# A change to a kernel

A Trainium2 kernel in raw Bass. Each change is traced through the code before it is run; then its result is given, and at the end why.

## The inputs

From the reference program:

~~~python
kernel_name = 'mk_xattn_ffn_d1_seqx_r8_822f3d'
~~~

The reference program's inputs, by name, type and shape:

~~~text
x: float32 [16, 128, 256]
ctx_2048: float32 [16, 128, 256]
L0_xattn_ssm_kernel: float32 [16, 256]
L0_xattn_D: float32 [16]
L0_ffn_w_gate: float32 [256, 8]
L0_ffn_W1: float32 [8, 256, 128]
L0_ffn_b1: float32 [8, 128]
L0_ffn_W2: float32 [8, 128, 256]
L0_ffn_b2: float32 [8, 256]
~~~

## The kernel

This version passes the check below. Parts that the changes do not touch are left out, as marked.

~~~python
from contextlib import ExitStack
import concourse.bass as bass
from concourse import mybir
B, HD, L = 16, 128, 256
H, DH = 16, 8
E, I = 8, 128
P = 128
GB = 4
G = B // GB
NC = L // P
CB = NC * GB
TOK = GB * P
ND = DH // 2 + 1
NPAIR = ND * DH
W = DH + ND - 1
HS = 2
STEPS = H // HS
HALF = H // 2
RING = 4
ZW = 72
EPS = 1e-5
EULER = 2.718281828459045
def block_kernel(nc, x, k_src, toep_src, d_src, wgate, w1, b1t, w2, b2, out):
    F32 = mybir.dt.float32
    F32R = mybir.dt.float32r
    ALU = mybir.AluOpType
    ACT = mybir.ActivationFunctionType
    AX = mybir.AxisListType.X
    ctx = ExitStack()
    with ctx:
        def sb(name, shape, dt=F32):
            return ctx.enter_context(nc.sbuf_tensor(name, shape, dt))
        def pb(name):
            return ctx.enter_context(nc.psum_tensor(name, [P, 512], F32))
        def sem(name):
            return ctx.enter_context(nc.semaphore(name))
        toep = sb("toep", [P, H, L])
        w1h = sb("w1h", [P, NC, E, I], F32R)
        w1l = sb("w1l", [P, NC, E, I], F32R)
        w2h = sb("w2h", [P, E, L], F32R)
        w2l = sb("w2l", [P, E, L], F32R)
        wg_sb = sb("wg_sb", [P, NC, E])
        wgh = sb("wgh", [P, NC, E], F32R)
        wgl = sb("wgl", [P, NC, E], F32R)
        b1_sb = sb("b1_sb", [P, E])
        b2_sb = sb("b2_sb", [2 * E, L])
        b2h = sb("b2h", [2 * E, L], F32R)
        b2l = sb("b2l", [2 * E, L], F32R)
        d_sb = sb("d_sb", [P, H])
        ident = sb("ident", [P, P])
# ... lines 51 to 56 left out
        x_sb = sb("x_sb", [P, B, L])
# ... lines 58 to 71 left out
        xn2 = sb("xn2", [P, GB, L])
# ... lines 73 to 86 left out
        first = sb("first", [P, GB])
# ... lines 88 to 97 left out
        comb2 = sb("comb2", [P, GB, 2 * E])
        cT = sb("cT", [2 * E, TOK], F32R)
        hg = sb("hg", [P, RING, TOK])
        hw = sb("hw", [P, RING, TOK])
        hh = sb("hh", [P, E, TOK], F32R)
        hl = sb("hl", [P, E, TOK], F32R)
        w1_raw = hw[:].rearrange("p r (e i) -> p (r e) i", i=I).rearrange("p (c e) i -> p c e i", c=NC)
        w2_raw = hg[:].rearrange("p r (e l) -> p (r e) l", l=L)
        y_ps = [pb(f"y_ps{i}") for i in range(2)]
        m1_ps = [pb(f"m1_ps{i}") for i in range(2)]
        ob_ps = [pb(f"ob_ps{i}") for i in range(2)]
        tr_ps = [pb(f"tr_ps{i}") for i in range(2)]
        down_ps = m1_ps + ob_ps
        x0_in = sem("x0_in")
        x_in = sem("x_in")
        kx_in = [sem(f"kx_in{i}") for i in range(2)]
        toep_in = [sem(f"toep_in{i}") for i in range(4)]
        d_in = sem("d_in")
        w_in = sem("w_in")
        stored = sem("stored")
        fill_ok = sem("fill_ok")
        consts = sem("consts")
        toep_mul = sem("toep_mul")
        toep_ok = sem("toep_ok")
        high_ok = sem("high_ok")
        low_ok = sem("low_ok")
        pick_ok = sem("pick_ok")
        moments1 = sem("moments1")
        rstd1 = sem("rstd1")
# ... lines 127 to 132 left out
        z_ok = sem("z_ok")
# ... lines 134 to 155 left out
        m1_ok = sem("m1_ok")
        gelu_ok = sem("gelu_ok")
        cb_ok = sem("cb_ok")
        hw_ok = sem("hw_ok")
        hh_ok = sem("hh_ok")
        hl_ok = sem("hl_ok")
        m2_ok = sem("m2_ok")
        out_ok = sem("out_ok")
        MOMENTS = 5
        PARTS = 4
        ROUTE_MAX, ROUTE_SECOND, ROUTE_PAIR = 2, 8, 16
        ROUTE = 25
        def after(eng, s, value):
            if not isinstance(value, int) or value > 0:
                eng.wait_ge(s, value)
        def batches(g, first, n):
            return bass.ds(g * GB + first, n)
        toep_rows = H // len(toep_in)
        block = ctx.enter_context(nc.Block())
        @block.sync
        def _(sp):
            def load_k(g, i):
                hs = slice(i * HALF, (i + 1) * HALF)
                src = k_src[bass.ds(g, 1), :, hs].rearrange("g p h n -> p (g h) n")
                sp.dma_start(kx[:, hs].rearrange("p h c b w -> p h (c b w)"), src).then_inc(kx_in[i], 16)
            def next_k(g):
                for i in range(2):
                    sp.wait_ge(kv_ok, g * STEPS + (i + 1) * (STEPS // 2))
                    load_k(g + 1, i)
            def store(n):
                for t in range(GB):
                    sp.wait_ge(out_ok, n * GB + t + 1)
                    sp.dma_start(out[batches(n, t, 1)].rearrange("b p l -> p b l"),
                                 x_sb[:, batches(n, t, 1), :]).then_inc(stored, 16)
            load_k(0, 0)
            sp.dma_start(x_sb[:, 0:GB, :], x[0:GB].rearrange("b p l -> p b l")).then_inc(x0_in, 16)
            sp.dma_start(d_sb[:], d_src).then_inc(d_in, 16)
            for i, s in enumerate(toep_in):
                h0 = i * toep_rows
                sp.dma_start(toep[:, h0:h0 + toep_rows, :], toep_src[:, h0:h0 + toep_rows, :]).then_inc(s, 16)
                if i == 0:
                    load_k(0, 1)
            sp.dma_start(x_sb[:, GB:B, :], x[GB:B].rearrange("b p l -> p b l")).then_inc(x_in, 16)
            for c in range(NC):
                sp.dma_start(w1_raw[:, c], w1[:, c * P:(c + 1) * P].rearrange("e p i -> p e i")).then_inc(w_in, 16)
            sp.dma_start(w2_raw[:], w2.rearrange("e i l -> i e l")).then_inc(w_in, 16)
            sp.dma_start(wg_sb[:], wgate.rearrange("(c p) e -> p c e", p=P)).then_inc(w_in, 16)
            sp.dma_start(b1_sb[:], b1t).then_inc(w_in, 16)
            sp.dma_start(b2_sb[0:E, :], b2).then_inc(w_in, 16)
            sp.dma_start(b2_sb[E:2 * E, :], b2).then_inc(w_in, 16)
            next_k(0)
            with nc.sync.Fori(1, G - 1) as g:
                next_k(g)
                store(g - 1)
            store(G - 2)
            store(G - 1)
            sp.wait_ge(stored, 16 * B)
        WEIGHTS = 7 * 16
        @block.tensor
        def _(pe):
            def product(o, parts, start, stop):
                (ah, al), (bh, bl) = parts
                nc.tensor.matmul(o, ah, bh, start=start, stop=False)
                nc.tensor.matmul(o, ah, bl, start=False, stop=False)
                return nc.tensor.matmul(o, al, bh, start=False, stop=stop)
            def inputs_T(n):
                after(pe, lT_ok, n - 1)
                after(pe, cT_ok, n - 1)
                pe.wait_ge(xn_ok, (n + 1) * GB)
                for c in range(NC):
                    for b in range(GB):
                        t = nc.tensor.transpose(tr_ps[c][:, b * P:(b + 1) * P],
                                                xn[:, b, c * P:(c + 1) * P], ident[:])
                    t.then_inc(xnT_ps, 1)
            def convolve(g, s, first=False):
                pe.wait_ge(kv_ok, g * STEPS + s + 1)
                for hh in range(HS):
                    h = s * HS + hh
                    if first and h % toep_rows == 0:
                        pe.wait_ge(toep_ok, h // toep_rows + 1)
                    after(pe, z_ok, g * H + h - 1)
                    yp, k = y_ps[h % 2], kv[:, s % RING, hh, :]
                    n = GB * NPAIR
                    nc.tensor.matmul(yp[:, 0:2 * n], toep[:, h, 0:P], k, start=True, stop=False)
                    nc.tensor.matmul(yp[:, n:2 * n], toep[:, h, P:2 * P], k[:, 0:n],
                                     start=False, stop=True).then_inc(y_ok, 1)
            def up(n, e):
                if e >= 2:
                    pe.wait_ge(gelu_ok, n * E + e - 1)
                else:
                    after(pe, out_ok, (n - 1) * GB + e + 1)
                for c in range(NC):
                    t = product(m1_ps[e % 2][:], ((w1h[:, c, e, :], w1l[:, c, e, :]), (xh[:, c, :], xl[:, c, :])),
                                c == 0, c == NC - 1)
                t.then_inc(m1_ok, 1)
            def combine_T(n):
                pe.wait_ge(route, (n + 1) * ROUTE)
                for t in range(GB):
                    last = nc.tensor.transpose(tr_ps[1][0:2 * E, t * P:(t + 1) * P], comb2[:, t, :], ident[:])
                last.then_inc(cT_ps, 1)
            def spread(n, e):
                if e == 0:
                    pe.wait_ge(cT_ok, n + 1)
                if e >= 2:
                    pe.wait_ge(hw_ok, n * E + e - 1)
                else:
                    after(pe, out_ok, n * GB + e - 1)
                nc.tensor.matmul(ob_ps[e % 2][:], pickr[:, e, :], cT[:], start=True, stop=True).then_inc(cb_ok, 1)
            def down(n, t, experts=range(E)):
                first, last = experts[0] == 0, experts[-1] == E - 1
                if first:
                    if t < 2:
                        pe.wait_ge(gelu_ok, n * E + 7 + t)
                    else:
                        pe.wait_ge(hw_ok, n * E + 5 + t)
                o = down_ps[t][:, 0:L]
                tok = slice(t * P, (t + 1) * P)
                for e in experts:
                    if t == 0:
                        pe.wait_ge(hl_ok, n * E + e + 1)
                    product(o, ((hh[:, e, tok], hl[:, e, tok]), (w2h[:, e, :], w2l[:, e, :])), e == 0, False)
                if last:
                    nc.tensor.matmul(o, cT[:, tok], b2h[:], start=False, stop=False)
                    nc.tensor.matmul(o, cT[:, tok], b2l[:], start=False, stop=True).then_inc(m2_ok, 1)
            def attention_T(g, nxt):
                pe.wait_ge(o_ok, (g + 1) * STEPS)
                for p in range(2):
                    if p == 0 and nxt:
                        pe.wait_ge(qx_ok[1], (g + 2) * NC)
                    for bb in range(2):
                        for c in range(NC):
                            t = nc.tensor.transpose(tr_ps[p][:, bb * L + c * P:bb * L + (c + 1) * P],
                                                    o_sb[:, c * GB + 2 * p + bb, :], ident[:])
                    t.then_inc(oT_ps, 1)
            def normed_T(g):
                pe.wait_ge(xn2_ok, (g + 1) * GB)
                for c in range(NC):
                    for b in range(GB):
                        t = nc.tensor.transpose(tr_ps[c][:, b * P:(b + 1) * P],
                                                xn2[:, b, c * P:(c + 1) * P], ident[:])
                    t.then_inc(x2T_ps, 1)
            def logits_T(g):
                pe.wait_ge(xl_ok, (g + 1) * NC)
                for c in range(NC):
                    m = product(tr_ps[0][0:E, :], ((wgh[:, c, :], wgl[:, c, :]), (xh[:, c, :], xl[:, c, :])),
                                c == 0, c == NC - 1)
                m.then_inc(lT_ps, 1)
            def logits(g):
                pe.wait_ge(lT_ok, g + 1)
                for t in range(GB):
                    m = nc.tensor.matmul(tr_ps[1][:, t * E:(t + 1) * E], lT[:, t * P:(t + 1) * P], ident[0:E, 0:E],
                                         start=True, stop=True)
                m.then_inc(logit_ps, 1)
            def iteration(t, prev, tail, nxt):
# ... lines 310 to 324 left out
                    spread(n, 5)
                    up(n, 7)
                if tail and nxt:
                    inputs_T(t + 1)
                if nxt:
                    convolve(t + 1, 0, not tail)
                if tail:
                    attention_T(t, nxt)
                if prev:
                    spread(n, 6)
                    spread(n, 7)
                if nxt:
                    convolve(t + 1, 1, not tail)
                if prev:
                    down(n, 0, range(0, 6))
                    down(n, 1, range(0, 6))
                    down(n, 2, range(0, 6))
                if tail:
                    normed_T(t)
                if prev:
                    down(n, 0, range(6, E))
                    down(n, 1, range(6, E))
                if tail:
                    if not prev:
                        pe.wait_ge(high_ok, PARTS)
                        pe.wait_ge(low_ok, PARTS)
                        pe.wait_ge(pick_ok, 1)
                    logits_T(t)
                if nxt:
                    convolve(t + 1, 2, not tail)
                if prev:
                    down(n, 2, range(6, E))
                if tail:
                    logits(t)
                if prev:
                    down(n, 3)
                if nxt:
                    convolve(t + 1, 3, not tail)
                if tail:
                    up(t, 0)
                    up(t, 1)
                    combine_T(t)
                    spread(t, 0)
                if nxt:
                    convolve(t + 1, 4, not tail)
                if tail:
                    up(t, 2)
                    spread(t, 1)
                if nxt:
                    convolve(t + 1, 5, not tail)
            pe.wait_ge(consts, 1)
            inputs_T(0)
            iteration(-1, False, False, True)
            iteration(0, False, True, True)
            with nc.tensor.Fori(1, G - 1) as t:
                iteration(t, True, True, True)
            iteration(G - 1, True, True, False)
            iteration(G, True, False, False)
        @block.scalar
        def _(act):
            def inputs(n, i):
                after(act, z_ok, (n - 1) * H + (i + 1) * HALF)
                hs = slice(i * HALF, (i + 1) * HALF)
                for c in range(NC):
                    act.wait_ge(xnT_ps, n * NC + c + 1)
                    src = tr_ps[c][:].rearrange("p (b h i) -> p b h i", b=GB, h=H)[:, :, hs, :]
                    d = qx[:, hs, c, :, :].rearrange("p h b w -> p b h w")
                    nc.scalar.copy(d[:, :, :, 0:DH], src)
                    nc.scalar.copy(d[:, :, :, DH:W], src[:, :, :, 0:W - DH]).then_inc(qx_ok[i], 1)
            def norm(g, dst, rs, sh, shift, done):
                act.wait_ge(shift, g + 1)
                for b in range(GB):
                    nc.scalar.activation(dst[:, b, :], x_sb[:, batches(g, b, 1), :].rearrange("p b l -> p (b l)"),
                                         ACT.Identity, bias=sh[:, b:b + 1], scale=rs[:, b:b + 1]).then_inc(done, 1)
            def norm1(n):
                after(act, xnT_ps, n * NC)
                norm(n, xn, rs1, sh1, shift1, xn_ok)
            def normed(g):
                after(act, x2T_ps, g * NC)
                norm(g, xn2, rs2, sh2, shift2, xn2_ok)
                after(act, m1_ok, g * E)
                for c in range(NC):
                    act.wait_ge(x2T_ps, g * NC + c + 1)
                    nc.scalar.copy(xh[:, c, :], tr_ps[c][:]).then_inc(xh_ok, 1)
                act.wait_ge(lT_ps, g + 1)
                nc.scalar.copy(lT[:], tr_ps[0][0:E, :]).then_inc(lT_ok, 1)
            def gelu(n, e):
                act.wait_ge(m1_ok, n * E + e + 1)
                if e >= RING:
                    act.wait_ge(hw_ok, n * E + e - RING + 1)
                nc.scalar.activation(hg[:, e % RING, :], m1_ps[e % 2][:], ACT.Gelu,
                                     bias=b1_sb[:, e:e + 1], scale=1.0).then_inc(gelu_ok, 1)
            def high(n, e):
                act.wait_ge(hw_ok, n * E + e + 1)
                nc.scalar.copy(hh[:, e, :], hw[:, e % RING, :]).then_inc(hh_ok, 1)
            def combine(n):
                act.wait_ge(cT_ps, n + 1)
                nc.scalar.copy(cT[:], tr_ps[1][0:2 * E, :]).then_inc(cT_ok, 1)
            def router(n):
                act.wait_ge(route, n * ROUTE + 2)
                nc.scalar.activation(lexp[:], lsub[:], ACT.Exp).then_inc(lexp_ok, 1)
            def iteration(t, prev, tail, nxt):
                n = t - 1
                if prev:
                    gelu(n, 4)
                    gelu(n, 5)
                    high(n, 2)
                if nxt:
                    norm1(t + 1)
                if prev:
                    high(n, 3)
                if nxt:
                    inputs(t + 1, 0)
                if prev:
                    gelu(n, 6)
                    gelu(n, 7)
                if nxt:
                    inputs(t + 1, 1)
                if prev:
                    for e in range(4, E):
                        high(n, e)
                if tail:
                    normed(t)
                    router(t)
                    gelu(t, 0)
                    gelu(t, 1)
                    combine(t)
                    gelu(t, 2)
                    gelu(t, 3)
                    high(t, 0)
                    high(t, 1)
            norm1(0)
            inputs(0, 0)
            inputs(0, 1)
            act.wait_ge(w_in, WEIGHTS)
            for dst, src in ((w1h, w1_raw), (w2h, w2_raw), (wgh, wg_sb[:]), (b2h, b2_sb[:])):
                nc.scalar.copy(dst[:], src).then_inc(high_ok, 1)
            iteration(0, False, True, True)
            with nc.scalar.Fori(1, G - 1) as t:
                iteration(t, True, True, True)
            iteration(G - 1, True, True, False)
            iteration(G, True, False, False)
        @block.vector
        def _(dve):
            def norm(g, st, mo, moments):
                k = [0]
                def step(ins):
                    k[0] += 1
                    ins.then_inc(moments, 1)
                    if k[0] < MOMENTS:
                        dve.wait_ge(moments, g * MOMENTS + k[0])
                for b in range(GB):
                    last = nc.vector.bn_stats(st[:, b, :], x_sb[:, batches(g, b, 1), :].rearrange("p b l -> p (b l)"))
                step(last)
                nc.vector.tensor_tensor(mo[:, 0], st[:, :, 1], st[:, :, 4], ALU.add)
                nc.vector.tensor_tensor(mo[:, 1], st[:, :, 1], st[:, :, 4], ALU.subtract)
                step(nc.vector.tensor_tensor(mo[:, 2], st[:, :, 2], st[:, :, 5], ALU.add))
                nc.vector.tensor_scalar(mo[:, 3], mo[:, 0], -0.5, None, ALU.mult)
                step(nc.vector.scalar_tensor_tensor(mo[:, 4], mo[:, 1], L / 4, mo[:, 1], ALU.mult, ALU.mult))
                step(nc.vector.tensor_tensor(mo[:, 5], mo[:, 4], mo[:, 2], ALU.add))
                step(nc.vector.tensor_scalar(mo[:, 6], mo[:, 5], 1 / L, EPS, ALU.mult, ALU.add))
                assert k[0] == MOMENTS
            def norm1(n):
                norm(n, st1, mo1, moments1)
            def norm2(g):
                norm(g, st2, mo2, moments2)
            def times_q(g, h):
                s, hh_ = h // HS, h % HS
                if h % HALF == 0:
                    dve.wait_ge(qx_ok[h // HALF], (g + 1) * NC)
                if hh_ == 0:
                    after(dve, o_ok, g * STEPS + s - RING + 1)
                dve.wait_ge(y_ok, g * H + h + 1)
                yv = y_ps[h % 2][:, 0:CB * NPAIR].rearrange("p (c d i) -> p c d i", c=CB, d=ND)
                q = qx[:, h, :, :, :].rearrange("p c b w -> p (c b) w")
# ... lines 500 to 505 left out
                mirror = rows[:, :, lo:lo + (ND - 2) * (DH + 1)].rearrange(
                    "p c (d i) -> p c d i", d=ND - 2)[:, :, :, 0:DH]
                nc.vector.tensor_tensor(mirror, yv[:, :, 1:ND - 1, :], q_near, ALU.mult).then_inc(z_ok, 1)
            def fold(g, s, k):
                if k == 0:
                    dve.wait_ge(z_ok, g * H + (s + 1) * HS)
                else:
                    dve.wait_ge(fold1, g * STEPS + s + 1)
                n = 32 >> k
                zz = z[:, s % RING].rearrange("p h c w -> p (h c) w")
                nc.vector.tensor_tensor(zz[:, :, 0:n], zz[:, :, 0:n], zz[:, :, n:2 * n],
                                        ALU.add).then_inc((fold1, fold2)[k], 1)
            def attend(g, s):
                for k in range(HS):
                    times_q(g, s * HS + k)
                    if s:
                        fold(g, s - 1, k)
            def attend_rest(g):
                for k in range(2):
                    fold(g, STEPS - 1, k)
            def residual(g):
                for p in range(2):
                    dve.wait_ge(oT_ps, g * 2 + p + 1)
                    xs = x_sb[:, batches(g, 2 * p, 2), :]
                    nc.vector.tensor_tensor(xs, xs, tr_ps[p][:].rearrange("p (b l) -> p b l", b=2),
                                            ALU.add).then_inc(x2_ok, 1)
            def stepper(n, done):
                k = [done]
                def step(ins, wait=True):
                    k[0] += 1
                    ins.then_inc(route, 1)
                    if wait:
                        dve.wait_ge(route, n * ROUTE + k[0])
                    return k[0]
                return step
            def wide(ap):
                return bass.AP(tensor=ap.tensor, offset=ap.offset, ap=[*ap.ap[:2], [0, E]])
            def router_max(n):
                step = stepper(n, 0)
                lg = tr_ps[1][:, 0:GB * E].rearrange("p (t e) -> p t e", t=GB)
                dve.wait_ge(logit_ps, n + 1)
                step(nc.vector.reduce_max(lmax[:], lg, AX))
                done = step(nc.vector.tensor_tensor(lsub[:], lg, wide(lmax[:]), ALU.subtract), wait=False)
                assert done == ROUTE_MAX
            def router_top(n):
                step = stepper(n, ROUTE_MAX)
                def first_of(found, oh):
                    step(nc.vector.tensor_tensor(eqr[:], found, rank_sb[:], ALU.mult))
                    step(nc.vector.reduce_max(first[:], eqr[:], AX))
                    step(nc.vector.tensor_tensor(oh, rank_sb[:], wide(first[:]), ALU.is_equal))
                dve.wait_ge(route, n * ROUTE + ROUTE_MAX)
                step(nc.vector.tensor_scalar(eq[:], lsub[:], 0.0, None, ALU.is_equal))
                first_of(eq[:], oh1[:])
# ... lines 559 to 562 left out
                first_of(eq[:], oh2[:])
                dve.wait_ge(lexp_ok, n + 1)
                step(nc.vector.reduce_sum(lsum[:], lexp[:], AX))
                step(nc.vector.reciprocal(lrec[:], lsum[:]))
                dve.wait_ge(exp2_ok, n + 1)
                step(nc.vector.tensor_tensor(raw2[:], exp2[:], lrec[:], ALU.mult))
                done = step(nc.vector.tensor_tensor(tdif[:], raw2[:], lrec[:], ALU.subtract), wait=False)
                assert done == ROUTE_PAIR
            def router_combine(n):
                step = stepper(n, ROUTE_PAIR)
                dve.wait_ge(texp_ok, n + 1)
                step(nc.vector.tensor_scalar(tden[:], texp[:], 1.0, None, ALU.add))
                step(nc.vector.reciprocal(tw[:, :, 0], tden[:]))
                step(nc.vector.tensor_tensor(tw[:, :, 1], texp[:], tw[:, :, 0], ALU.mult))
                step(nc.vector.tensor_tensor(oh1w[:], oh1[:], wide(tw[:, :, 0]), ALU.mult), wait=False)
                step(nc.vector.tensor_tensor(oh2w[:], oh2[:], wide(tw[:, :, 1]), ALU.mult))
                step(nc.vector.tensor_tensor(comb[:], oh1w[:], oh2w[:], ALU.add))
                step(nc.vector.tensor_copy(combh[:], comb[:]))
                step(nc.vector.tensor_copy(comb2[:, :, 0:E], combh[:].bitcast(F32)), wait=False)
                done = step(nc.vector.tensor_tensor(comb2[:, :, E:2 * E], comb[:], combh[:].bitcast(F32),
                                                    ALU.subtract), wait=False)
                assert done == ROUTE
            def weigh(n, e):
                dve.wait_ge(gelu_ok, n * E + e + 1)
                dve.wait_ge(cb_ok, n * E + e + 1)
                if e >= RING:
                    dve.wait_ge(hh_ok, n * E + e - RING + 1)
                    dve.wait_ge(hl_ok, n * E + e - RING + 1)
                nc.vector.tensor_tensor(hw[:, e % RING, :], hg[:, e % RING, :], ob_ps[e % 2][:],
                                        ALU.mult).then_inc(hw_ok, 1)
            def lows(g):
                for c in range(NC):
                    dve.wait_ge(xh_ok, g * NC + c + 1)
                    nc.vector.tensor_tensor(xl[:, c, :], tr_ps[c][:], xh[:, c, :].bitcast(F32),
                                            ALU.subtract).then_inc(xl_ok, 1)
            def finish(n, t):
                dve.wait_ge(m2_ok, n * GB + t + 1)
                xs = x_sb[:, batches(n, t, 1), :].rearrange("p b l -> p (b l)")
                nc.vector.tensor_tensor(xs, xs, down_ps[t][:, 0:L], ALU.add).then_inc(out_ok, 1)
            def iteration(t, prev, tail, nxt):
                n = t - 1
                if tail:
                    if nxt:
                        norm1(t + 1)
                    attend(t, 6)
                if prev:
                    weigh(n, 2)
                    weigh(n, 3)
                if tail:
                    attend(t, 7)
                    attend_rest(t)
                if prev:
                    weigh(n, 4)
                    weigh(n, 5)
                if nxt:
                    attend(t + 1, 0)
                if tail:
                    residual(t)
                    dve.wait_ge(x2_ok, (t + 1) * 2)
                if prev:
                    weigh(n, 6)
                if tail:
                    norm2(t)
                if prev:
                    weigh(n, 7)
                if nxt:
                    attend(t + 1, 1)
                if tail:
                    lows(t)
                if nxt:
                    attend(t + 1, 2)
                if prev:
                    finish(n, 0)
                if tail:
                    router_max(t)
                    router_top(t)
                if prev:
                    finish(n, 1)
                    finish(n, 2)
                if tail:
                    router_combine(t)
                if prev:
                    finish(n, 3)
                if nxt:
                    attend(t + 1, 3)
                if tail:
                    weigh(t, 0)
                if nxt:
                    attend(t + 1, 4)
                if tail:
                    weigh(t, 1)
                if nxt:
                    attend(t + 1, 5)
            nc.vector.memset(z[:, :, :, :, NPAIR:ZW], 0.0)
            dve.wait_ge(x0_in, 16)
            norm1(0)
            dve.wait_ge(consts, 1)
            dve.wait_ge(d_in, 16)
            idb = bass.AP(tensor=ident, offset=0, ap=[[P, P], [0, H], [1, P]])
            diag = xn2[:].rearrange("p b l -> p (b l)")
            toep_heads = toep_rows
            for i, s in enumerate(toep_in):
                dwide = bass.AP(tensor=d_sb, offset=i * toep_rows, ap=[[H, P], [1, toep_rows], [0, P]])
                d1 = diag[:, (i % 2) * toep_rows * P:(i % 2 + 1) * toep_rows * P].rearrange("p (h l) -> p h l", l=P)
                idb = bass.AP(tensor=ident, offset=0, ap=[[P, P], [0, toep_rows], [1, P]])
                nc.vector.tensor_tensor(d1, idb, dwide, ALU.mult).then_inc(toep_mul, 1)
                dve.wait_ge(toep_mul, i + 1)
                dve.wait_ge(s, 16)
                hs = slice(i * toep_rows, (i + 1) * toep_rows)
                nc.vector.tensor_tensor(toep[:, hs, 0:P], toep[:, hs, 0:P], d1, ALU.add).then_inc(toep_ok, 1)
            iteration(-1, False, False, True)
            weights = [(w1l, w1_raw, w1h), (w2l, w2_raw, w2h), (wgl, wg_sb[:], wgh), (b2l, b2_sb[:], b2h)]
            for i, (low, full, high) in enumerate(weights):
                dve.wait_ge(high_ok, i + 1)
                nc.vector.tensor_tensor(low[:], full, high[:].bitcast(F32), ALU.subtract).then_inc(low_ok, 1)
            dve.wait_ge(consts, 2)
            nc.vector.tensor_copy(pickr[:], pick[:]).then_inc(pick_ok, 1)
            dve.wait_ge(x_in, 16)
            iteration(0, False, True, True)
            with nc.vector.Fori(1, G - 1) as t:
                iteration(t, True, True, True)
            iteration(G - 1, True, True, False)
            iteration(G, True, False, False)
        @block.gpsimd
        def _(pool):
            def rstd(g, mo, rs, sh, moments, rstd_, shift):
                pool.wait_ge(moments, (g + 1) * MOMENTS)
                nc.gpsimd.tensor_tensor(rs[:], mo[:, 6], half[:], ALU.pow).then_inc(rstd_, 1)
                pool.wait_ge(rstd_, g + 1)
                nc.gpsimd.tensor_tensor(sh[:], mo[:, 3], rs[:], ALU.mult).then_inc(shift, 1)
            def rstd_1(n):
                rstd(n, mo1, rs1, sh1, moments1, rstd1, shift1)
            def rstd_2(g):
                rstd(g, mo2, rs2, sh2, moments2, rstd2, shift2)
            def pairs(g, s):
                if s % (STEPS // 2) == 0:
                    pool.wait_ge(kx_in[s * HS // HALF], (g + 1) * 16)
                after(pool, y_ok, g * H + (s - RING + 1) * HS)
                k = kx[:, s * HS:(s + 1) * HS].rearrange("p h c b w -> p (h c b) w")
                near = bass.AP(tensor=k.tensor, offset=k.offset, ap=[*k.ap[:2], [0, ND], [1, DH]])
                far = bass.AP(tensor=k.tensor, offset=k.offset, ap=[*k.ap[:2], [1, ND], [1, DH]])
                dst = kv[:, s % RING].rearrange("p h (c d i) -> p (h c) d i", d=ND, i=DH)
                nc.gpsimd.tensor_tensor(dst, near, far, ALU.mult).then_inc(kv_ok, 1)
            def folds(g, s):
                zz = z[:, s % RING].rearrange("p h c w -> p (h c) w")
                n = g * STEPS + s + 1
                pool.wait_ge(fold2, n)
                nc.gpsimd.tensor_tensor(zz[:, :, 0:8], zz[:, :, 0:8], zz[:, :, 8:16], ALU.add).then_inc(fold3, 1)
                pool.wait_ge(fold3, n)
                if s == 0:
                    after(pool, oT_ps, g * 2)
                dst = o_sb[:, :, s * HS * DH:(s + 1) * HS * DH].rearrange("p c (h j) -> p h c j", h=HS)
                zh = z[:, s % RING]
                nc.gpsimd.tensor_tensor(dst, zh[:, :, :, 0:8], zh[:, :, :, 64:72], ALU.add).then_inc(o_ok, 1)
            def low(n, e):
                pool.wait_ge(hh_ok, n * E + e + 1)
                nc.gpsimd.tensor_tensor(hl[:, e, :], hw[:, e % RING, :], hh[:, e, :].bitcast(F32),
                                        ALU.subtract).then_inc(hl_ok, 1)
            def second_exp(n):
                pool.wait_ge(route, n * ROUTE + ROUTE_SECOND)
                nc.gpsimd.tensor_tensor(exp2[:], euler[:], second[:], ALU.pow).then_inc(exp2_ok, 1)
            def pair_exp(n):
                pool.wait_ge(route, n * ROUTE + ROUTE_PAIR)
                nc.gpsimd.tensor_tensor(texp[:], euler[:], tdif[:], ALU.pow).then_inc(texp_ok, 1)
            def iteration(t, prev, tail, nxt):
                n = t - 1
                if tail and nxt:
                    rstd_1(t + 1)
                if prev:
                    low(n, 1)
                    low(n, 2)
                if tail:
                    folds(t, 5)
                    if nxt:
                        pairs(t + 1, 0)
                if prev:
                    low(n, 3)
                if tail:
                    folds(t, 6)
                    folds(t, 7)
                    if nxt:
                        pairs(t + 1, 1)
                if prev:
                    low(n, 4)
                    low(n, 5)
                if nxt:
                    pairs(t + 1, 2)
                if tail:
                    rstd_2(t)
                if prev:
                    low(n, 6)
                    low(n, 7)
                if nxt:
                    pairs(t + 1, 3)
                    folds(t + 1, 0)
                    pairs(t + 1, 4)
                    folds(t + 1, 1)
                if tail:
                    second_exp(t)
                    pair_exp(t)
                if nxt:
                    pairs(t + 1, 5)
                    folds(t + 1, 2)
                    pairs(t + 1, 6)
                    folds(t + 1, 3)
                if tail:
                    low(t, 0)
                if nxt:
                    pairs(t + 1, 7)
                    folds(t + 1, 4)
            nc.gpsimd.memset(half[:], -0.5)
            nc.gpsimd.memset(euler[:], EULER)
            nc.gpsimd.memset(ones[:], 1.0).then_inc(fill_ok, 1)
            pool.wait_ge(fill_ok, 1)
            nc.gpsimd.affine_select(ident[:], ones[:], [[-1, P]], compare_op=ALU.is_equal, fill=0.0,
                                    base=0, channel_multiplier=1).then_inc(consts, 1)
            rstd_1(0)
            for s in range(2):
                pairs(0, s)
            nc.gpsimd.iota(rank_sb[:], [[0, GB], [-1, E]], base=E, channel_multiplier=0,
                           allow_small_or_imprecise_dtypes=True)
            nc.gpsimd.memset(pick[:], 0.0).then_inc(fill_ok, 1)
            for r in range(2):
                pool.wait_ge(fill_ok, 2 + r)
                nc.gpsimd.affine_select(pick[:], pick[:], [[-1, E], [0, P]], compare_op=ALU.not_equal, fill=1.0,
                                        base=-r * E, channel_multiplier=1).then_inc((fill_ok, consts)[r], 1)
            iteration(-1, False, False, True)
            iteration(0, False, True, True)
# ... lines 791 to 794 left out
def kernel(x, ctx_2048, L0_xattn_ssm_kernel, L0_xattn_D, L0_ffn_w_gate, L0_ffn_W1, L0_ffn_b1, L0_ffn_W2, L0_ffn_b2):
# ... lines 796 to 814 left out
    args = [nc.dram_tensor(name, a.shape, mybir.dt.from_np(a.dtype), kind="ExternalInput").ap()
            for name, a in arrays.items()]
    out = nc.dram_tensor("out", (B, HD, L), mybir.dt.float32, kind="ExternalOutput").ap()
# ... lines 818 to 821 left out
~~~

## The check

Each version is built for the chip and then run in the instruction-level simulator with its race detector on. The run must end, and the outputs must be finite and agree with the reference within bounds. A version can fail by a data race, a semaphore race, a deadlock, NaN or inf, wrong values, a read of memory that it has not written, or a refusal by the build. The simulator fills memory that was never written with NaN and refuses most reads of bytes that still belong to an earlier tile. The race detector takes semaphore waits and drains, with what follows from them, as order. Queue order serves between TensorE's matmuls and transposes, except in the row-tile case below; on another engine it does not order a compute instruction's write after an earlier compute instruction's read, whatever the distance. It also counts as data races, when nothing orders them, two engines on one PSUM bank and 32-partition quadrant, reads included; two matmuls from different row tiles of one tiling mode into one bank and quadrant; and two Pool instructions in which different Q7 cores both read or both write the same 16 partitions, the cores being counted from each operand's start partition. A wait on an engine's compute instruction covers its earlier compute instructions. Most reads of SBUF or PSUM bytes last written under another tensor's name are refused, padding included.

## Change 1, to the kernel above

~~~diff
--- before.py
+++ after.py
@@ -101,6 +101,7 @@
         hw = sb("hw", [P, RING, TOK])
         hh = sb("hh", [P, E, TOK], F32R)
         hl = sb("hl", [P, E, TOK], F32R)
+        diag = hg[:].rearrange("p r (q l) -> p (r q) l", l=P)
         w1_raw = hw[:].rearrange("p r (e i) -> p (r e) i", i=I).rearrange("p (c e) i -> p c e i", c=NC)
         w2_raw = hg[:].rearrange("p r (e l) -> p (r e) l", l=L)
         y_ps = [pb(f"y_ps{i}") for i in range(2)]
@@ -108,6 +109,7 @@
         ob_ps = [pb(f"ob_ps{i}") for i in range(2)]
         tr_ps = [pb(f"tr_ps{i}") for i in range(2)]
         down_ps = m1_ps + ob_ps
+        last_ps = y_ps + tr_ps
         x0_in = sem("x0_in")
         x_in = sem("x_in")
         kx_in = [sem(f"kx_in{i}") for i in range(2)]
@@ -117,7 +119,7 @@
         stored = sem("stored")
         fill_ok = sem("fill_ok")
         consts = sem("consts")
-        toep_mul = sem("toep_mul")
+        diag_ok = sem("diag_ok")
         toep_ok = sem("toep_ok")
         high_ok = sem("high_ok")
         low_ok = sem("low_ok")
@@ -159,10 +161,12 @@
         hw_ok = sem("hw_ok")
         hh_ok = sem("hh_ok")
         hl_ok = sem("hl_ok")
+        hl2_ok = sem("hl2_ok")
         m2_ok = sem("m2_ok")
         out_ok = sem("out_ok")
         MOMENTS = 5
         PARTS = 4
+        LOW_POOL = 5
         ROUTE_MAX, ROUTE_SECOND, ROUTE_PAIR = 2, 8, 16
         ROUTE = 25
         def after(eng, s, value):
@@ -187,9 +191,9 @@
                     sp.wait_ge(out_ok, n * GB + t + 1)
                     sp.dma_start(out[batches(n, t, 1)].rearrange("b p l -> p b l"),
                                  x_sb[:, batches(n, t, 1), :]).then_inc(stored, 16)
+            sp.dma_start(d_sb[:], d_src).then_inc(d_in, 16)
+            sp.dma_start(x_sb[:, 0:GB, :], x[0:GB].rearrange("b p l -> p b l")).then_inc(x0_in, 16)
             load_k(0, 0)
-            sp.dma_start(x_sb[:, 0:GB, :], x[0:GB].rearrange("b p l -> p b l")).then_inc(x0_in, 16)
-            sp.dma_start(d_sb[:], d_src).then_inc(d_in, 16)
             for i, s in enumerate(toep_in):
                 h0 = i * toep_rows
                 sp.dma_start(toep[:, h0:h0 + toep_rows, :], toep_src[:, h0:h0 + toep_rows, :]).then_inc(s, 16)
@@ -198,6 +202,7 @@
             sp.dma_start(x_sb[:, GB:B, :], x[GB:B].rearrange("b p l -> p b l")).then_inc(x_in, 16)
             for c in range(NC):
                 sp.dma_start(w1_raw[:, c], w1[:, c * P:(c + 1) * P].rearrange("e p i -> p e i")).then_inc(w_in, 16)
+            sp.wait_ge(toep_ok, len(toep_in))
             sp.dma_start(w2_raw[:], w2.rearrange("e i l -> i e l")).then_inc(w_in, 16)
             sp.dma_start(wg_sb[:], wgate.rearrange("(c p) e -> p c e", p=P)).then_inc(w_in, 16)
             sp.dma_start(b1_sb[:], b1t).then_inc(w_in, 16)
@@ -261,22 +266,29 @@
                 else:
                     after(pe, out_ok, n * GB + e - 1)
                 nc.tensor.matmul(ob_ps[e % 2][:], pickr[:, e, :], cT[:], start=True, stop=True).then_inc(cb_ok, 1)
-            def down(n, t, experts=range(E)):
-                first, last = experts[0] == 0, experts[-1] == E - 1
-                if first:
-                    if t < 2:
+            def outputs(n, t, experts, last=False):
+                if experts[0] == 0:
+                    if last:
+                        if t == 0:
+                            pe.wait_ge(z_ok, (n + 1) * H)
+                    elif t < 2:
                         pe.wait_ge(gelu_ok, n * E + 7 + t)
                     else:
                         pe.wait_ge(hw_ok, n * E + 5 + t)
-                o = down_ps[t][:, 0:L]
+                o = (last_ps if last else down_ps)[t][:, 0:L]
                 tok = slice(t * P, (t + 1) * P)
                 for e in experts:
-                    if t == 0:
-                        pe.wait_ge(hl_ok, n * E + e + 1)
+                    if t == 0 and e < LOW_POOL:
+                        pe.wait_ge(hl_ok, n * LOW_POOL + e + 1)
+                    elif t == 0:
+                        pe.wait_ge(hl2_ok, n * (E - LOW_POOL) + e - LOW_POOL + 1)
                     product(o, ((hh[:, e, tok], hl[:, e, tok]), (w2h[:, e, :], w2l[:, e, :])), e == 0, False)
-                if last:
+                if experts[-1] == E - 1:
                     nc.tensor.matmul(o, cT[:, tok], b2h[:], start=False, stop=False)
                     nc.tensor.matmul(o, cT[:, tok], b2l[:], start=False, stop=True).then_inc(m2_ok, 1)
+            def down(n, experts, last=False):
+                for t in range(GB):
+                    outputs(n, t, experts, last)
             def attention_T(g, nxt):
                 pe.wait_ge(o_ok, (g + 1) * STEPS)
                 for p in range(2):
@@ -328,6 +340,8 @@
                     inputs_T(t + 1)
                 if nxt:
                     convolve(t + 1, 0, not tail)
+                    if not tail:
+                        inputs_T(t + 1)
                 if tail:
                     attention_T(t, nxt)
                 if prev:
@@ -336,50 +350,58 @@
                 if nxt:
                     convolve(t + 1, 1, not tail)
                 if prev:
-                    down(n, 0, range(0, 6))
-                    down(n, 1, range(0, 6))
-                    down(n, 2, range(0, 6))
+                    down(n, range(LOW_POOL))
                 if tail:
                     normed_T(t)
                 if prev:
-                    down(n, 0, range(6, E))
-                    down(n, 1, range(6, E))
+                    outputs(n, 0, range(LOW_POOL, E))
+                    outputs(n, 1, range(LOW_POOL, E))
                 if tail:
                     if not prev:
                         pe.wait_ge(high_ok, PARTS)
+                        pe.wait_ge(low_ok, 1)
+                    logits_T(t)
+                if nxt:
+                    convolve(t + 1, 2, not tail)
+                if prev:
+                    outputs(n, 2, range(LOW_POOL, E))
+                if tail:
+                    logits(t)
+                if prev:
+                    outputs(n, 3, range(LOW_POOL, E))
+                if nxt:
+                    convolve(t + 1, 3, not tail)
+                if tail:
+                    if not prev:
                         pe.wait_ge(low_ok, PARTS)
                         pe.wait_ge(pick_ok, 1)
-                    logits_T(t)
-                if nxt:
-                    convolve(t + 1, 2, not tail)
-                if prev:
-                    down(n, 2, range(6, E))
-                if tail:
-                    logits(t)
-                if prev:
-                    down(n, 3)
-                if nxt:
-                    convolve(t + 1, 3, not tail)
-                if tail:
                     up(t, 0)
                     up(t, 1)
                     combine_T(t)
+                    up(t, 2)
                     spread(t, 0)
                 if nxt:
                     convolve(t + 1, 4, not tail)
                 if tail:
-                    up(t, 2)
                     spread(t, 1)
                 if nxt:
                     convolve(t + 1, 5, not tail)
+            def last_group(n):
+                up(n, 3)
+                spread(n, 2)
+                for e in range(4, E):
+                    up(n, e)
+                    spread(n, e - 1)
+                    down(n, range(e - 4, e - 3), True)
+                spread(n, E - 1)
+                down(n, range(E - 4, E), True)
             pe.wait_ge(consts, 1)
-            inputs_T(0)
             iteration(-1, False, False, True)
             iteration(0, False, True, True)
             with nc.tensor.Fori(1, G - 1) as t:
                 iteration(t, True, True, True)
             iteration(G - 1, True, True, False)
-            iteration(G, True, False, False)
+            last_group(G - 1)
         @block.scalar
         def _(act):
             def inputs(n, i):
@@ -446,24 +468,30 @@
                 if tail:
                     normed(t)
                     router(t)
+                    if not prev:
+                        act.wait_ge(low_ok, PARTS)
                     gelu(t, 0)
                     gelu(t, 1)
                     combine(t)
                     gelu(t, 2)
+                    high(t, 0)
                     gelu(t, 3)
-                    high(t, 0)
                     high(t, 1)
             norm1(0)
             inputs(0, 0)
             inputs(0, 1)
             act.wait_ge(w_in, WEIGHTS)
-            for dst, src in ((w1h, w1_raw), (w2h, w2_raw), (wgh, wg_sb[:]), (b2h, b2_sb[:])):
+            for dst, src in ((wgh, wg_sb[:]), (w1h, w1_raw), (w2h, w2_raw), (b2h, b2_sb[:])):
                 nc.scalar.copy(dst[:], src).then_inc(high_ok, 1)
             iteration(0, False, True, True)
             with nc.scalar.Fori(1, G - 1) as t:
                 iteration(t, True, True, True)
             iteration(G - 1, True, True, False)
-            iteration(G, True, False, False)
+            for e in range(4, E):
+                gelu(G - 1, e)
+                high(G - 1, e - 2)
+            high(G - 1, E - 2)
+            high(G - 1, E - 1)
         @block.vector
         def _(dve):
             def norm(g, st, mo, moments):
@@ -587,18 +615,27 @@
                 dve.wait_ge(cb_ok, n * E + e + 1)
                 if e >= RING:
                     dve.wait_ge(hh_ok, n * E + e - RING + 1)
-                    dve.wait_ge(hl_ok, n * E + e - RING + 1)
+                    dve.wait_ge(hl_ok, n * LOW_POOL + e - RING + 1)
                 nc.vector.tensor_tensor(hw[:, e % RING, :], hg[:, e % RING, :], ob_ps[e % 2][:],
                                         ALU.mult).then_inc(hw_ok, 1)
+            def low(n, e):
+                dve.wait_ge(hh_ok, n * E + e + 1)
+                nc.vector.tensor_tensor(hl[:, e, :], hw[:, e % RING, :], hh[:, e, :].bitcast(F32),
+                                        ALU.subtract).then_inc(hl2_ok, 1)
+            def weight_low(i):
+                part, full, high = ((wgl, wg_sb[:], wgh), (w1l, w1_raw, w1h), (w2l, w2_raw, w2h),
+                                    (b2l, b2_sb[:], b2h))[i]
+                dve.wait_ge(high_ok, i + 1)
+                nc.vector.tensor_tensor(part[:], full, high[:].bitcast(F32), ALU.subtract).then_inc(low_ok, 1)
             def lows(g):
                 for c in range(NC):
                     dve.wait_ge(xh_ok, g * NC + c + 1)
                     nc.vector.tensor_tensor(xl[:, c, :], tr_ps[c][:], xh[:, c, :].bitcast(F32),
                                             ALU.subtract).then_inc(xl_ok, 1)
-            def finish(n, t):
+            def finish(n, t, last=False):
                 dve.wait_ge(m2_ok, n * GB + t + 1)
                 xs = x_sb[:, batches(n, t, 1), :].rearrange("p b l -> p (b l)")
-                nc.vector.tensor_tensor(xs, xs, down_ps[t][:, 0:L], ALU.add).then_inc(out_ok, 1)
+                nc.vector.tensor_tensor(xs, xs, (last_ps if last else down_ps)[t][:, 0:L], ALU.add).then_inc(out_ok, 1)
             def iteration(t, prev, tail, nxt):
                 n = t - 1
                 if tail:
@@ -627,8 +664,17 @@
                     weigh(n, 7)
                 if nxt:
                     attend(t + 1, 1)
+                if prev:
+                    for e in range(LOW_POOL, E):
+                        low(n, e)
+                elif tail:
+                    weight_low(0)
+                    weight_low(1)
                 if tail:
                     lows(t)
+                    if not prev:
+                        weight_low(2)
+                        weight_low(3)
                 if nxt:
                     attend(t + 1, 2)
                 if prev:
@@ -656,25 +702,12 @@
             nc.vector.memset(z[:, :, :, :, NPAIR:ZW], 0.0)
             dve.wait_ge(x0_in, 16)
             norm1(0)
-            dve.wait_ge(consts, 1)
-            dve.wait_ge(d_in, 16)
-            idb = bass.AP(tensor=ident, offset=0, ap=[[P, P], [0, H], [1, P]])
-            diag = xn2[:].rearrange("p b l -> p (b l)")
-            toep_heads = toep_rows
             for i, s in enumerate(toep_in):
-                dwide = bass.AP(tensor=d_sb, offset=i * toep_rows, ap=[[H, P], [1, toep_rows], [0, P]])
-                d1 = diag[:, (i % 2) * toep_rows * P:(i % 2 + 1) * toep_rows * P].rearrange("p (h l) -> p h l", l=P)
-                idb = bass.AP(tensor=ident, offset=0, ap=[[P, P], [0, toep_rows], [1, P]])
-                nc.vector.tensor_tensor(d1, idb, dwide, ALU.mult).then_inc(toep_mul, 1)
-                dve.wait_ge(toep_mul, i + 1)
+                dve.wait_ge(diag_ok, i + 1)
                 dve.wait_ge(s, 16)
                 hs = slice(i * toep_rows, (i + 1) * toep_rows)
-                nc.vector.tensor_tensor(toep[:, hs, 0:P], toep[:, hs, 0:P], d1, ALU.add).then_inc(toep_ok, 1)
+                nc.vector.tensor_tensor(toep[:, hs, 0:P], toep[:, hs, 0:P], diag[:, hs], ALU.add).then_inc(toep_ok, 1)
             iteration(-1, False, False, True)
-            weights = [(w1l, w1_raw, w1h), (w2l, w2_raw, w2h), (wgl, wg_sb[:], wgh), (b2l, b2_sb[:], b2h)]
-            for i, (low, full, high) in enumerate(weights):
-                dve.wait_ge(high_ok, i + 1)
-                nc.vector.tensor_tensor(low[:], full, high[:].bitcast(F32), ALU.subtract).then_inc(low_ok, 1)
             dve.wait_ge(consts, 2)
             nc.vector.tensor_copy(pickr[:], pick[:]).then_inc(pick_ok, 1)
             dve.wait_ge(x_in, 16)
@@ -682,7 +715,12 @@
             with nc.vector.Fori(1, G - 1) as t:
                 iteration(t, True, True, True)
             iteration(G - 1, True, True, False)
-            iteration(G, True, False, False)
+            for e in range(2, E):
+                weigh(G - 1, e)
+            for e in range(LOW_POOL, E):
+                low(G - 1, e)
+            for t in range(GB):
+                finish(G - 1, t, True)
         @block.gpsimd
         def _(pool):
             def rstd(g, mo, rs, sh, moments, rstd_, shift):
@@ -728,30 +766,26 @@
                 n = t - 1
                 if tail and nxt:
                     rstd_1(t + 1)
-                if prev:
+                    pairs(t + 1, 0)
+                if prev:
+                    low(n, 0)
                     low(n, 1)
+                if tail:
+                    folds(t, 5)
+                if prev:
                     low(n, 2)
-                if tail:
-                    folds(t, 5)
-                    if nxt:
-                        pairs(t + 1, 0)
-                if prev:
-                    low(n, 3)
                 if tail:
                     folds(t, 6)
                     folds(t, 7)
                     if nxt:
                         pairs(t + 1, 1)
                 if prev:
+                    low(n, 3)
                     low(n, 4)
-                    low(n, 5)
                 if nxt:
                     pairs(t + 1, 2)
                 if tail:
                     rstd_2(t)
-                if prev:
-                    low(n, 6)
-                    low(n, 7)
                 if nxt:
                     pairs(t + 1, 3)
                     folds(t + 1, 0)
@@ -765,9 +799,6 @@
                     folds(t + 1, 2)
                     pairs(t + 1, 6)
                     folds(t + 1, 3)
-                if tail:
-                    low(t, 0)
-                if nxt:
                     pairs(t + 1, 7)
                     folds(t + 1, 4)
             nc.gpsimd.memset(half[:], -0.5)
@@ -776,9 +807,15 @@
             pool.wait_ge(fill_ok, 1)
             nc.gpsimd.affine_select(ident[:], ones[:], [[-1, P]], compare_op=ALU.is_equal, fill=0.0,
                                     base=0, channel_multiplier=1).then_inc(consts, 1)
+            pool.wait_ge(d_in, 16)
+            for i in range(len(toep_in)):
+                d_wide = bass.AP(tensor=d_sb, offset=i * toep_rows, ap=[[H, P], [1, toep_rows], [0, P]])
+                nc.gpsimd.affine_select(diag[:, i * toep_rows:(i + 1) * toep_rows], d_wide, [[0, toep_rows], [-1, P]],
+                                        compare_op=ALU.is_equal, fill=0.0, base=0,
+                                        channel_multiplier=1).then_inc(diag_ok, 1)
+            pairs(0, 0)
             rstd_1(0)
-            for s in range(2):
-                pairs(0, s)
+            pairs(0, 1)
             nc.gpsimd.iota(rank_sb[:], [[0, GB], [-1, E]], base=E, channel_multiplier=0,
                            allow_small_or_imprecise_dtypes=True)
             nc.gpsimd.memset(pick[:], 0.0).then_inc(fill_ok, 1)
~~~

### Trace

1. Hunks in order.
   - `diag` becomes a view of `hg` (16 blocks of 128 columns), bytes that `w2_raw` also uses.
   - `last_ps = y_ps + tr_ps`.
   - `toep_mul` becomes `diag_ok`; `hl2_ok` and `LOW_POOL = 5` are new.
   - SP: `d_sb` and the first x load go first; the `w2_raw` load waits `toep_ok` 4.
   - PE: `down` becomes `outputs` plus `down`; experts split 5/3; `inputs_T(0)` moves behind `convolve(0, 0)`; `up(t, 2)` moves earlier; `low_ok` waits split; `last_group` is new.
   - ACT: `wgh` is copied first; `low_ok` wait before `gelu(0, 0)`; `high(t, 0)` before `gelu(t, 3)`; new last group.
   - DVE: `low`, `weight_low`, `finish(..., last)`; shorter toep loop; new last group.
   - Pool: `affine_select` builds `diag`; `pairs(t+1, 0)` comes earlier; lows are 0 to 4, all under `prev`.

2. Is `diag` right and legal? `hg` holds 4*512 = 2048 elements, viewed as 16 x 128. The input AP `[[H, P], [1, toep_rows], [0, P]]` gives d[p, h] along l. Predicate `p - l == 0` keeps it, else 0.0. The result equals the old `ident * d`. All operands are SBUF, so the Trainium skill's PSUM page, which bars Pool from PSUM, is not touched. `pool.wait_ge(d_in, 16)` orders the read of `d_sb`.

3. Does anything collide in `hg`? DVE waits `diag_ok` i+1 and reads `diag[:, hs]`. The w2 DMA waits `toep_ok` 4, behind all four reads and, through `diag_ok`, all four Pool writes. ACT and DVE then read `w2_raw` under the same tensor `hg`, after `w_in` 112 and `high_ok`. `gelu(0, 0)` overwrites `hg[0]` after `act.wait_ge(low_ok, PARTS)`; each low waited on its high, so ACT's own earlier reads are covered too.

4. And `hw` (`w1_raw`)? `weigh(0, 0)` waits `gelu_ok` 1, which lies after `low_ok` 4. DVE's own read in `weight_low(1)` is therefore ordered by a semaphore round trip, not by queue order.

5. Can the start-up deadlock? SP issues d, x0, k half 0, toep 0, k half 1, toep 1 to 3, x rest and w1 before it waits for `toep_ok` 4. DVE needs x0, `diag_ok` and toep; Pool needs `d_in`. None of these needs w2. PE `convolve(0, 0)` needs `kv_ok` 1 and `toep_ok` 1; its `z_ok` values are -1 and 0, hence skipped. `inputs_T(0)` then needs `xn_ok` 4, from `rstd_1(0)`, which follows `pairs(0, 0)`. `convolve(0, 1)` needs `z_ok` 1, hence qx, hence xnT, already issued. No cycle.

6. Do the weight parts match? The ACT order wgh, w1h, w2h, b2h agrees with `weight_low` 0 to 3. `logits_T(0)` waits `high_ok` 4 and `low_ok` 1 = wgl. `up(0, 0)` follows `low_ok` 4 and `pick_ok` 1. DVE places parts 0 and 1 before `lows(0)` and 2 and 3 after it; ACT's wait comes after `router(0)`, whose route increments come later on DVE than all four parts. That is satisfiable.

7. Counts of the lows. Pool in iteration t does `low(n, 0..4)`: `hl_ok` rises 5 per group. DVE does 5, 6, 7: `hl2_ok` rises 3. For n = 1, PE waits `hl_ok` 6 to 10 and `hl2_ok` 4, 5, 6. `weigh(n, 4..7)` waits `hl_ok` n*5+1 to n*5+4, that is lows 0 to 3, the slots being overwritten. Correct.

8. Who protects `hw[0]` against `low(n, 4)`, and `hw[1..3]` against DVE lows 5 to 7? `weigh(n+1, 0)` waits `cb_ok` from `spread(n+1, 0)`, issued after PE waited for `hl_ok` n*5+5 and `hl2_ok` n*3+3. The same path covers rewriting `hh` and `hl`: the spread follows every output matmul of the old group. DVE `low` reads `hw` behind `hh_ok`, itself behind `hw_ok`.

9. Steady-state cycle? PE's `down(n, range(5))` now includes t = 3, waiting `hw_ok` n*8+8, before `normed_T(t)`. `weigh(n, 7)` comes after `norm2(t)`, which needs `oT_ps` from the earlier `attention_T`, and after Pool `low(n, 3)`. Pool reaches that after `folds(t, 7)` and `pairs(t+1, 1)`, which waits for convolution (t, 5). `high(n, 3)` needs only weigh 3. `low(n, 4)` needs `high(n, 4)`, behind `inputs(t+1, 1)`, whose transposes precede `convolve(t+1, 0)`. None waits for `normed_T`. DVE lows 5 to 7 need ACT highs issued before `normed(t)`. It closes.

10. The moved `pairs(t+1, 0)` waits `y_ok` (t+1)*16-6, meaning step 4 of group t, the last user of slot 0, issued one PE iteration earlier. Its `kx_in[0]` load follows `kv_ok` t*8+4. At t = G-1 `nxt` is false. `pairs(t+1, 7)` and `folds(t+1, 4)` need no low.

11. PSUM in the split: four groups stay open in m1_ps 0 and 1 and ob_ps 0 and 1, each in its own bank. The Trainium skill's PSUM page says a start clears bits only in its own bank and quadrants, so other starts do no harm. `m2_ok` is raised in order t = 0, 1, 2, 3. `up(t, 2)` waits `gelu_ok` t*8+1, the read of `m1_ps[0]`; `gelu(t, 0)` needs nothing from `spread(t, 0)`.

12. Last group, n = 3. PE: up 3, spread 2; e=4: up 4 (`gelu_ok` 27), spread 3 (`hw_ok` 26), outputs of expert 0 with `z_ok` 64 and `hl_ok` 16; e=5: `gelu_ok` 28, `hw_ok` 27, `hl_ok` 17; e=6: 29, 28, 18; e=7: 30, 29, 19; then spread 7 (`hw_ok` 30) and experts 4 to 7 with `hl_ok` 20, `hl2_ok` 10, 11, 12. ACT runs gelu 4, high 2, gelu 5, high 3, gelu 6, high 4, gelu 7, high 5, 6, 7. At e=6, `hl_ok` 18 needs high 2, after gelu 4 and weigh 2, both available. Weigh 6 and 7 need `hl_ok` 18 and 19; DVE lows follow. No circular wait.

13. Are the `last_ps` banks free? The last y_ps readers are `times_q`, covered by `z_ok` 64. `tr_ps[0]` was read by `lows` (`xl_ok`) and the lT copy (`lT_ok`); `tr_ps[1]` by the router (`route`) and the cT copy (`cT_ok`), all waited on by PE. `finish` reads bank t after `m2_ok`, while PE writes other banks. Experts 0 to 3 come one at a time and 4 to 7 together; only e = 0 starts and only the tail stops.

14. Left out: the head of PE's `iteration`, part of `times_q`, and the end of Pool's block, where the call with t = G would supply `low(3, 0..4)`. The diff does not touch them and the printed counts rest on that call.

15. Weighing: no fault found. The riskiest new access is `gelu(0, 0)` and the w2 DMA over `hg`, which has held `diag`; `sp.wait_ge(toep_ok, len(toep_in))` and `act.wait_ge(low_ok, PARTS)` close it. Next is `last_ps`, its `y_ps` half closed by the `z_ok` wait and its `tr_ps` half by the other waits of step 13. The forecast is a pass, with remaining doubt on the unseen Pool tail.

Verdict before the run: it passes the check (chance of passing: 88 in 100).

### Result

The version passed the check.

## Why change 1 passed

A near version deadlocked:

~~~text
DeadlockException: Deadlock detected!
simulate(): machine quiescent with 47 timeline(s) still parked — deadlock:
  core 0 I-1363: parked on SemWait { wait: SyncWait { sync_type: semaphore, id: 153, ant_name: Some("hw_ok"), wait_mode: sem_ge_reg, wait_value: None, wait_reg: Some("Activation_tmp_1339") }, receive_overhead_ns: 8 }
  core 0 I-2016: parked on SemWait { wait: SyncWait { sync_type: semaphore, id: 155, ant_name: Some("hl_ok"), wait_mode: sem_ge_reg, wait_value: None, wait_reg: Some("DVE_tmp_1906") }, receive_overhead_ns: 7 }
[cut]
~~~

From that version to this one:

~~~diff
--- before.py
+++ after.py
@@ -616,5 +616,5 @@
                 if e >= RING:
                     dve.wait_ge(hh_ok, n * E + e - RING + 1)
-                    dve.wait_ge(hl_ok, n * E + e - RING + 1)
+                    dve.wait_ge(hl_ok, n * LOW_POOL + e - RING + 1)
                 nc.vector.tensor_tensor(hw[:, e % RING, :], hg[:, e % RING, :], ob_ps[e % 2][:],
                                         ALU.mult).then_inc(hw_ok, 1)
~~~

The easiest place to break is the credit that `weigh` takes from Pool before it overwrites a slot of `hw`. The change cuts Pool's lows to experts 0 to 4, so `hl_ok` rises `LOW_POOL` = 5 times per group, and DVE counts experts 5 to 7 on `hl2_ok`. `dve.wait_ge(hl_ok, n * LOW_POOL + e - RING + 1)` follows that: for n = 1 and e = 4 to 7 it asks 6 to 9, the values that `low(1, 0)` to `low(1, 3)` produce.

The near version kept `n * E`. At n = 0 both forms ask 1 to 4, so the first group gets through. At n = 1 it asks 9, 10, 11, 12, but the count stands at 10 after `low(1, 4)`. The eleventh increment is `low(2, 0)`, which needs `weigh(2, 0)`, later on the same DVE queue, so `weigh(1, 6)` can never start. The message fits: a DVE wait on `hl_ok` with a register value, as inside the `Fori`, and an Activation wait on `hw_ok`, likely `high(1, 6)` wanting 15. The printed part gives no values, so the expert is derived from the code. The rule is the code's own: a wait value must use the number of increments made per group.

On a chip. No chip run of this version is shown, and a pass in the simulator leaves that open.

The trace in hindsight. Step 7 decided it: 5 increments of `hl_ok` and 3 of `hl2_ok` per group, with `weigh` asking n*5+1 to n*5+4. Recounted for n = 1, PE's waits are 6 to 10 and 4, 5, 6, as written. Step 12's last-group values also hold: `hl_ok` 16 to 20, `hl2_ok` 10 to 12, `z_ok` 64. Step 14 rested on left-out lines, the Pool tail that must supply `low(3, 0)` to `low(3, 4)`; the pass settles that doubt for the simulator. Step 15 ranked `hg` and `last_ps` as riskiest and did not name the `hl_ok` count, though step 7 had closed it.

To carry over. When part of a producer's work moves to another engine with its own semaphore, recompute the per-group multiplier in every wait on the old semaphore. Test it at the second group, since at n = 0 a stale multiplier of `n` gives the same values.
